# A change to a kernel

A Trainium2 kernel in Tile for eight cores. Each change is traced through the code before it is run; then its result is given, and at the end why.

## The inputs

From the reference program:

~~~python
kernel_name = 'mk_recurrent_d1_jaxref_r8_e57d2d'
~~~

The reference program's inputs, by name, type and shape, before any split over the cores:

~~~text
L0_attn_x: bfloat16 [1, 1024, 256]
L0_attn_Wq: bfloat16 [256, 256]
L0_attn_Wk: bfloat16 [256, 256]
L0_attn_Wv: bfloat16 [256, 256]
L0_attn_Wo: bfloat16 [256, 256]
L0_attn_lambda_q1: bfloat16 [16]
L0_attn_lambda_k1: bfloat16 [16]
L0_attn_lambda_q2: bfloat16 [16]
L0_attn_lambda_k2: bfloat16 [16]
L0_attn_g: bfloat16 [32]
L0_ffn_gate_w: bfloat16 [16, 256]
L0_ffn_expert_bias: bfloat16 [16]
L0_ffn_w1: bfloat16 [16, 256, 176]
L0_ffn_w2: bfloat16 [16, 176, 256]
L0_ffn_w3: bfloat16 [16, 256, 176]
L0_ffn_sw1: bfloat16 [256, 352]
L0_ffn_sw2: bfloat16 [352, 256]
L0_ffn_sw3: bfloat16 [256, 352]
~~~

## The kernel

This version passes the check below.

~~~python
import math
import concourse.bass as bass
from concourse import mybir
from concourse.libnrt import PhysicalAddress, logical_to_physical_core_id
from concourse.replica_groups import get_dma_mask_from_physical
F32 = mybir.dt.float32
BF = mybir.dt.bfloat16
ALU = mybir.AluOpType
ACTF = mybir.ActivationFunctionType
AX = mybir.AxisListType
ET = mybir.EngineType
LAMBDA_INIT = 0.8 - 0.6 * math.exp(-0.3 * 12)
EPS = 1e-5
NEG = -1.0e30
SAFE = 1e30
GROUPS = [list(range(8))]
SPIN = (15, 6, 6, 3)
def input_shard_spec():
    return {"L0_attn_x": (None, ("core_a", "core_b", "hbm"), None)}
def route_to_first(arm, r):
    first = arm.logical - arm.logical % 8
    dst = logical_to_physical_core_id(first, arm.node_id_4)
    mask = get_dma_mask_from_physical(logical_to_physical_core_id(first + r, arm.node_id_4), dst)
    return PhysicalAddress.from_phys(dst, node_id=arm.node_id_4), mask, bin(mask).count("1")
def kernel(tc, ins, outs):
    nc = tc.nc
    out = outs[0]
    ins = {k: v[tuple(slice(None) for _ in v.shape)] for k, v in ins.items()}
    x = ins["L0_attn_x"]
    V, A, T, G, S = nc.vector, nc.scalar, nc.tensor, nc.gpsimd, nc.sync
    with (
        tc.sbuf_pool(name="sb", bufs=1) as sb,
        tc.psum_pool(name="ps", bufs=1) as ps,
        tc.manual_schedule(engines={ET.PE, ET.Activation, ET.DVE, ET.Pool, ET.SP}),
    ):
        def tile(shape, dt, name, **kw):
            return sb.tile(shape, dt, name=name, **kw)
        def sm(name, dt=F32, n=512):
            return ps.tile([128, n], dt, tag="sm", bufs=3, name=name)
        def after(inst, dep, why):
            tc.add_manual_dep(inst.ins, dep.ins.name,
                              mybir.DependencyInfo(mybir.DependencyClass.Sync, mybir.DependencyReason.DATA),
                              reason=why)
        xo = tile([128, 256], BF, "xo")
        wq = tile([128, 2, 256], BF, "wq")
        wk = tile([128, 2, 256], BF, "wk")
        wv = tile([128, 2, 256], BF, "wv")
        gw = tile([16, 256], BF, "gw")
        biasb = tile([128, 16], BF, "biasb")
        w1 = tile([128, 4, 1424], BF, "w1")
        w3 = tile([128, 4, 1424], BF, "w3")
        sw1 = tile([128, 736], BF, "sw1")
        sw3 = tile([128, 736], BF, "sw3")
        w2b = tile([128, 16, 256], BF, "w2b")
        w2s = tile([128, 8, 256], BF, "w2s")
        cwb = tile([128, 16], BF, "cwb")
        cwT = tile([16, 128], BF, "cwT")
        CW = tile([128, 16, 128], BF, "CW")
        cwd = tc.dram_tile([16, 128], BF, name="cwd")
        sw2 = tile([128, 3, 256], BF, "sw2")
        wo = tile([128, 2, 256], BF, "wo")
        lamv = tile([128, 4, 16], BF, "lamv")
        gv = tile([128, 1], BF, "gv")
        ident = tile([128, 128], BF, "ident")
        ones = tile([128, 128], BF, "ones")
        epsc = tile([128, 1], F32, "epsc")
        expo = tile([128, 8], F32, "expo")
        warm = tile([128, 512], BF, "warm")
        every = [tile([128, 4, 256], BF, f"every{i}") for i in range(2)]
        srcQ = tile([128, 4, 128], BF, "srcQ")
        srcK = tile([128, 4, 128], BF, "srcK")
        srcV = tile([128, 8, 33], BF, "srcV")
        qa = tile([64, 8, 128], BF, "qa")
        ka = tile([64, 8, 128], BF, "ka")
        vA = tile([128, 8, 33], BF, "vA")
        os_ = tile([128, 8, 32], BF, "os_")
        orx = tile([128, 8, 32], BF, "orx")
        hT = tile([128, 27, 128], BF, "hT")
        def pk(name, e=None):
            s = ins[name] if e is None else ins[name][e]
            if e is None:
                return s.rearrange("(p k) c -> p k c", k=2)
            return s.rearrange("e (p k) c -> p e k c", k=2)
        def load4(g):
            e = slice(4 * g, 4 * g + 4)
            for t, n in ((w1, "L0_ffn_w1"), (w3, "L0_ffn_w3")):
                yield S.dma_start(out=t[:, g, 0:1408].rearrange("p (e k c) -> p e k c", e=4, k=2),
                                  in_=pk(n, e))
        S.dma_start(out=xo[:], in_=x[0])
        S.dma_start(out=wk[:], in_=pk("L0_attn_Wk"))
        S.dma_start(out=wq[:], in_=pk("L0_attn_Wq"))
        S.dma_start(out=gw[:], in_=ins["L0_ffn_gate_w"])
        S.dma_start(out=wv[:], in_=pk("L0_attn_Wv"))
        list(load4(0))
        S.dma_start(out=biasb[:], in_=ins["L0_ffn_expert_bias"].partition_broadcast(128))
        G1 = load4(1)
        next(G1)
        for i, n in enumerate(("q1", "k1", "q2", "k2")):
            S.dma_start(out=lamv[:, i, :], in_=ins["L0_attn_lambda_" + n].partition_broadcast(128))
        V.memset(warm[:], 0.0)
        V.memset(epsc[:], EPS)
        V.memset(expo[:], -0.5)
        rl16 = tile([128, 4, 2, 2], F32, "rl16")
        okl = tile([128, 32], BF, "okl")
        flag = tile([1, 1], mybir.dt.int32, "flag")
        sqs = [tile([128, 2, 33], F32, f"sq{i}") for i in range(2)]
        for t in sqs:
            V.memset(t[:, :, 32:33], 32.0 * EPS)
        for t in every:
            G.memset(t[:].rearrange("p r d -> p (r d)").bitcast(F32), 0.0)
        V.memset(srcK[:], 1.0)
        V.memset(srcV[:], 1.0)
        for t in (w1, w3):
            V.memset(t[:, :, 1408:], 0.0)
        for t in (sw1, sw3):
            V.memset(t[:, 704:], 0.0)
        V.memset(w2s[:].rearrange("p a b -> p (a b)").bitcast(F32), 0.0)
        G.memset(ident[:], 0.0)
        G.affine_select(out=ident[:], in_=ident[:], compare_op=ALU.not_equal, fill=1.0,
                        base=0, pattern=[[-1, 128]], channel_multiplier=1)
        G.memset(ones[:], 1.0)
        pw = ps.tile([128, 1024], F32, tag="sp", bufs=2, name="pw")
        def spin(n):
            for _ in range(n):
                T.matmul(pw[:, 0:128], lhsT=warm[:, 0:128], rhs=warm[:, 0:128], start=True, stop=True)
        spin(SPIN[0])
        with tc.collective(replica_groups=GROUPS, shared_outs=[qa[:], ka[:], vA[:]], sems=3) as cc:
            st = tile([128, 6], F32, "st")
            mv = tile([128, 2], F32, "mv")
            rstd = tile([128, 1], F32, "rstd")
            xn = tile([128, 256], BF, "xn")
            xoT = tile([128, 2, 128], BF, "xoT")
            xrT = tile([128, 2, 128], BF, "xrT")
            gT = tile([128, 2, 16], BF, "gT")
            wqp = tile([128, 2, 2, 128], BF, "wqp")
            wkp = tile([128, 2, 2, 128], BF, "wkp")
            junk = tile([128, 1], F32, "junk")
            A.activation(junk[:], epsc[:], ACTF.Sqrt, bias=epsc[:])
            for k in range(2):
                G.tensor_copy(wkp[:, k].rearrange("p s (h d) -> p s h d", h=8),
                              wk[:, k].rearrange("p (h s d) -> p s h d", h=8, s=2))
            prt = sm("prt", BF, 1024)
            for k in range(2):
                T.transpose(prt[:, 128 * k : 128 * k + 128], xo[:, k::2], ident[:])
            spin(SPIN[1])
            V.bn_stats(out=st[:], in_=xo[:])
            V.bn_aggr(out=mv[:], in_=st[:])
            A.copy(xrT[:], prt[:, 0:256].rearrange("p (k t) -> p k t", k=2))
            A.activation(rstd[:], mv[:, 1:2], ACTF.Sqrt, bias=epsc[:])
            V.reciprocal(rstd[:], rstd[:])
            for k in range(2):
                A.copy(wqp[:, k].rearrange("p s (h d) -> p s h d", h=8),
                       wq[:, k].rearrange("p (h s d) -> p s h d", h=8, s=2))
            V.tensor_scalar(out=xn[:], in0=xo[:], scalar1=mv[:, 0:1], scalar2=rstd[:],
                            op0=ALU.subtract, op1=ALU.mult)
            A.activation(junk[:], epsc[:], ACTF.Exp)
            pg = sm("pg", BF, 1024)
            for k in range(2):
                T.transpose(pg[:, 16 * k : 16 * k + 16], gw[:, k::2], ident[0:16, 0:16])
            A.copy(gT[:], pg[:, 0:32].rearrange("p (k e) -> p k e", k=2))
            spin(SPIN[2])
            pt = sm("pt", BF, 1024)
            for k in range(2):
                T.transpose(pt[:, 128 * k : 128 * k + 128], xn[:, k::2], ident[:])
            V.tensor_copy(xoT[:], pt[:, 0:256].rearrange("p (k t) -> p k t", k=2))
            spin(SPIN[3])
            pk_ = sm("pk_")
            pq_ = [ps.tile([128, 1024], F32, tag="sp", bufs=2, name="pq0"), sm("pq1")]
            for p, w in (((pk_, pk_), wkp), (pq_, wqp)):
                for i in range(2):
                    o0 = 128 * i if p[0] is p[1] else 0
                    for k in range(2):
                        T.matmul(p[i][:, o0 : o0 + 128], lhsT=w[:, k, i, :],
                                 rhs=xoT[:, k, :], start=(k == 0), stop=(k == 1))
            pv = sm("pv")
            for k in range(2):
                T.matmul(pv[:, 0:256], lhsT=xoT[:, k, :], rhs=wv[:, k, :], start=(k == 0), stop=(k == 1))
            for s in range(2):
                V.tensor_copy(srcK[:, 2 * s, :], pk_[:, 128 * s : 128 * s + 128])
                A.copy(srcQ[:, 2 * s, :], pq_[s][:, 0:128])
            for s in range(2):
                ecp = V.scalar_tensor_tensor(out=srcQ[:, 2 * s + 1, :], in0=srcK[:, 2 * s, :], scalar=-1.0,
                                             in1=pq_[s][:, 0:128], op0=ALU.mult, op1=ALU.mult)
            A.copy(srcV[:, :, 0:32], pv[:, 0:256].rearrange("p (h d) -> p h d", h=8))
            pat = "R (S a) c t -> S (c a) R t"
            ik = cc.remote_dma_broadcast_einops(ka[:], srcK[:], remote_sem=cc.sems[0], rearrange=pat)
            iq = cc.remote_dma_broadcast_einops(qa[:], srcQ[:], remote_sem=cc.sems[1], rearrange=pat)
            iv = cc.remote_dma_broadcast_einops(vA[:], srcV[:], remote_sem=cc.sems[2], rearrange="R p S f -> S p R f")
            cc.wait_inc(cc.sems[0], ik, acquire=[ka[:]])
            cc.wait_inc(cc.sems[1], iq, acquire=[qa[:]])
            cc.wait_inc(cc.sems[2], iv, acquire=[vA[:]])
        after(next(G1), ecp, "weights behind the exchange")
        list(load4(2))
        list(load4(3))
        pl = sm("pl")
        for k in range(2):
            T.matmul(pl[:, 0:16], lhsT=xrT[:, k, :], rhs=gT[:, k, :], start=(k == 0), stop=(k == 1))
        for k in range(2):
            T.matmul(pl[:, 16:32], lhsT=ones[:], rhs=gT[:, k, :], start=(k == 0), stop=(k == 1))
        lm = tile([128, 2, 16], F32, "lm")
        ls = tile([128, 2, 1], F32, "ls")
        nlam = tile([128, 1], F32, "nlam")
        gsc = tile([128, 1], F32, "gsc")
        wos = tile([128, 2, 256], BF, "wos")
        gsum = tile([128, 16], F32, "gsum")
        lg = tile([128, 16], F32, "lg")
        hr = tile([128, 1], F32, "hr")
        bias2 = tile([128, 16], F32, "bias2")
        th0 = tile([128, 16], F32, "th0")
        sc = tile([128, 16], F32, "sc")
        sel = tile([128, 16], F32, "sel")
        gs = tile([128, 8], F32, "gs")
        m8 = tile([128, 8], F32, "m8")
        gm = tile([128, 4], F32, "gm")
        mk = tile([128, 16], F32, "mk")
        m8b = tile([128, 8], F32, "m8b")
        cw = tile([128, 16], F32, "cw")
        cs_ = tile([128, 1], F32, "cs_")
        V.tensor_scalar(out=gsum[:], in0=pl[:, 16:32], scalar1=mv[:, 0:1], scalar2=None, op0=ALU.mult)
        V.tensor_scalar(out=hr[:], in0=rstd[:], scalar1=0.5, scalar2=None, op0=ALU.mult)
        V.tensor_tensor(out=lg[:], in0=pl[:, 0:16], in1=gsum[:], op=ALU.subtract)
        A.activation(th0[:], lg[:], ACTF.Tanh, scale=hr[:])
        V.tensor_scalar(out=bias2[:], in0=biasb[:], scalar1=2.0, scalar2=None, op0=ALU.mult)
        V.memset(gs[:], NEG)
        lv = lamv[:].rearrange("p (a b) d -> p a b d", b=2)
        V.tensor_mul(lm[:], lv[:, :, 0, :], lv[:, :, 1, :])
        sel4 = sel[:].rearrange("p (g e) -> p g e", g=4)
        def route(i):
            if i == 0:
                V.tensor_add(sel[:], th0[:], bias2[:])
                V.tensor_scalar(out=sc[:], in0=th0[:], scalar1=1.0, scalar2=None, op0=ALU.add)
            elif i == 1:
                V.tensor_reduce(out=gs[:, 0:4], in_=sel4, axis=AX.X, op=ALU.max)
                V.tensor_reduce(out=ls[:], in_=lm[:], axis=AX.X, op=ALU.add)
            elif i == 2:
                V.max(out=m8[:], in_=gs[:])
            elif i == 3:
                V.tensor_scalar(out=gm[:], in0=gs[:, 0:4], scalar1=m8[:, 1:2], scalar2=NEG, op0=ALU.is_lt, op1=ALU.mult)
            elif i == 4:
                V.tensor_tensor(out=mk[:].rearrange("p (g e) -> p g e", g=4), in0=sel4,
                                in1=gm[:].unsqueeze(2).to_broadcast([128, 4, 4]), op=ALU.add)
            elif i == 5:
                V.max(out=m8b[:], in_=mk[:])
            elif i == 6:
                V.scalar_tensor_tensor(out=cw[:], in0=mk[:], scalar=m8b[:, 3:4], in1=sc[:], op0=ALU.is_ge, op1=ALU.mult,
                                       accum_out=cs_[:])
            elif i == 7:
                V.reciprocal(cs_[:], cs_[:])
            else:
                V.tensor_scalar(out=cwb[:], in0=cw[:], scalar1=cs_[:], scalar2=0.5, op0=ALU.mult, op1=ALU.mult)
        PA, U = {}, {}
        CH = {g: (4 * g, 4) for g in range(4)}
        CH.update({4: (16, 4), 5: (20, 4), 6: (24, 3)})
        def ffn_mm(g, half):
            pp = sm(("pa", "pb")[half])
            PA[g, half] = pp
            w, sw = ((w1, sw1), (w3, sw3))[half]
            for c in range(CH[g][1]):
                cs = slice(128 * c, 128 * c + 128)
                for k in range(2):
                    parts = [(0, 128)] if g not in (4, 5) else [(0, 64), (64, 64)]
                    for n, (p0, m) in enumerate(parts):
                        if g < 4:
                            lhsT = w[:, g, 352 * c + 176 * k :][:, 0:128]
                        elif g < 6:
                            e = 8 * (g - 4) + 2 * c + n
                            lhsT = w[:, e // 4, 352 * (e % 4) + 176 * k + 128 :][:, 0:64]
                        else:
                            lhsT = sw[:, 352 * k + 128 * c :][:, 0:128]
                        T.matmul(pp[p0 : p0 + m, cs], lhsT=lhsT, rhs=xoT[:, k, :], start=(k == 0), stop=(k == 1))
        TH, UU, B = {}, {}, {}
        def ffn_tanh(g):
            n = 128 * CH[g][1]
            TH[g] = tile([128, 512], BF, "th", tag="th", bufs=7)
            A.activation(TH[g][:, 0:n], PA[g, 0][:, 0:n], ACTF.Tanh, scale=0.5)
        def ffn_evac(g):
            n = 128 * CH[g][1]
            B[g] = tile([128, 512], BF, "bs", tag="bs", bufs=7)
            A.copy(B[g][:, 0:n], PA[g, 1][:, 0:n])
        def ffn_u(g):
            n = 128 * CH[g][1]
            UU[g] = tile([128, 512], BF, "u", tag="u", bufs=7)
            V.scalar_tensor_tensor(out=UU[g][:, 0:n], in0=TH[g][:, 0:n], scalar=1.0, in1=PA[g, 0][:, 0:n],
                                   op0=ALU.add, op1=ALU.mult)
        def ffn_h(g):
            c0, nc_ = CH[g]
            n = 128 * nc_
            h = hT[:, c0 : c0 + nc_, :].rearrange("p k t -> p (k t)")
            b = B.get(g, PA[g, 1])
            if g < 6:
                V.tensor_tensor(out=h, in0=UU[g][:, 0:n], in1=b[:, 0:n], op=ALU.mult)
            else:
                V.scalar_tensor_tensor(out=h, in0=UU[g][:, 0:n], scalar=0.5, in1=b[:, 0:n], op0=ALU.mult, op1=ALU.mult)
        def ffn_gate(g, n, eng):
            c0, nc_ = CH[g]
            if g < 4:
                h = hT[:, c0 : c0 + 4, :]
                w = CW[:, c0 : c0 + 4, :]
            else:
                r = slice(64 * n, 64 * n + 64)
                h = hT[r, c0 : c0 + 4, :]
                w = CW[r, 8 * (g - 4) + n : 8 * (g - 4) + 8 : 2, :]
            eng.tensor_tensor(out=h, in0=h, in1=w, op=ALU.mult)
        PCT = []
        def pct():
            PCT.append(sm("pct", BF, 1024))
            T.transpose(PCT[0][0:16, 0:128], cwb[:], ident[:])
        def late_loads():
            S.dma_start(out=cwd[:], in_=cwT[:])
            for t, n in ((sw1, "L0_ffn_sw1"), (sw3, "L0_ffn_sw3")):
                S.dma_start(out=t[:, 0:704].rearrange("p (k c) -> p k c", k=2), in_=pk(n))
            S.dma_start(out=wo[:], in_=ins["L0_attn_Wo"].rearrange("(k p) c -> p k c", p=128))
            for i in range(4):
                S.dma_start(out=gv[32 * i : 32 * i + 32, :], in_=ins["L0_attn_g"].unsqueeze(1))
            w2i = ins["L0_ffn_w2"]
            S.dma_start(out=CW[:].rearrange("p e t -> p (e t)"),
                        in_=cwd[:].rearrange("e t -> (e t)").partition_broadcast(128))
            S.dma_start(out=w2b[:, 0:8], in_=w2i[0:8, 0:128].rearrange("e p d -> p e d"))
            S.dma_start(out=w2b[:, 8:16], in_=w2i[8:16, 0:128].rearrange("e p d -> p e d"))
            for n in range(2):
                S.dma_start(out=w2s[64 * n : 64 * n + 48], in_=w2i[n::2, 128:176].rearrange("e p d -> p e d"))
            S.dma_start(out=sw2[:, 0:2], in_=ins["L0_ffn_sw2"][0:256].rearrange("(k p) d -> p k d", p=128))
            S.dma_start(out=sw2[0:96, 2], in_=ins["L0_ffn_sw2"][256:352])
        def nlam_():
            V.tensor_scalar(out=nlam[:], in0=ls[:, 1, :], scalar1=ls[:, 0, :], scalar2=-LAMBDA_INIT,
                            op0=ALU.subtract, op1=ALU.add)
        def g_part():
            V.tensor_scalar(out=gsc[:], in0=gv[:], scalar1=0.5 * math.sqrt(32.0) * (1.0 - LAMBDA_INIT), scalar2=None, op0=ALU.mult)
        units = []
        for q in range(4):
            units.append((q, q))
            units += [(q, i) for i in range(q)]
        SP, P, O = {}, {}, {}
        O2 = ps.tile([128, 512], F32, tag="O", bufs=1, name="O2")
        def scores(u, n=0):
            q, i = units[u]
            sp = ps.tile([128, 2, 512], F32, tag="sp", bufs=2, name="sp")
            SP[u] = sp
            for _ in range(n):
                T.matmul(sp[:, 0, 0:128], lhsT=warm[:, 0:128], rhs=warm[:, 0:128], start=True, stop=True)
            for b in range(2):
                kb = 2 * i + b
                t0, n = (2 * q, 256) if not (q == i and b == 1) else (2 * q + 1, 128)
                for s in range(2):
                    r = slice(32 * s, 32 * s + 32)
                    T.matmul(sp[:, s, 256 * b : 256 * b + n], lhsT=ka[r, kb, :],
                             rhs=qa[r, t0 : t0 + n // 128, :], start=True, stop=True, skip_group_check=True)
        def expo_(u):
            q, i = units[u]
            p = tile([128, 2, 512], BF, "P", tag="P", bufs=10)
            P[u] = p
            w = 384 if q == i else 512
            A.activation(p[:, :, 0:w], SP[u][:, :, 0:w], ACTF.Exp, scale=0.25)
        def diag(u):
            q, i = units[u]
            p = P[u]
            d = p[:].rearrange("p s (b c) -> p s b c", b=2)[:, :, :, 0:128]
            G.affine_select(out=d, in_=d, compare_op=ALU.is_ge, fill=0.0, base=0,
                            pattern=[[0, 2], [0, 2], [1, 128]], channel_multiplier=-1)
        seen = {}
        def pvmul(u):
            q, i = units[u]
            seen[q] = seen.get(q, 0) + 1
            first, last = seen[q] == 1, seen[q] == q + 1
            if first:
                O[q] = O2[:, 256 * (q % 2) : 256 * (q % 2) + 132].rearrange("p (a b c) -> p a b c", a=2, b=2)
            todo = [(s, b, j) for s in range(2) for b in range(2) for j in range(2) if not (i == q and b == 1 and j == 0)]
            for n, (s, b, j) in enumerate(todo):
                c = 256 * b + 128 * (j if not (i == q and b == 1) else 0)
                T.matmul(O[q][:, j, s, :], lhsT=P[u][:, s, c : c + 128], rhs=vA[:, 2 * i + b, :],
                         start=(first and n == 0), stop=(last and n == len(todo) - 1), skip_group_check=True)
        def post(q):
            o = O[q]
            rl = rl16[:, q].unsqueeze(3)
            on = tile([128, 2, 2, 32], F32, "on", tag="on", bufs=4)
            od = tile([128, 2, 32], F32, "od", tag="od", bufs=4)
            sq = sqs[q % 2]
            ms = tile([128, 2], F32, "ms", tag="ms", bufs=4)
            V.reciprocal(rl, o[:, :, :, 32:33])
            yield
            V.tensor_tensor(out=on[:].rearrange("p a b c -> p (a b) c"), in0=o[:, :, :, 0:32].rearrange("p a b c -> p (a b) c"),
                            in1=rl.rearrange("p a b c -> p (a b) c").to_broadcast([128, 4, 32]), op=ALU.mult)
            yield
            V.scalar_tensor_tensor(out=od[:], in0=on[:, :, 1, :], scalar=nlam[:], in1=on[:, :, 0, :], op0=ALU.mult, op1=ALU.add)
            yield
            V.tensor_mul(sq[:, :, 0:32], od[:], od[:])
            yield
            V.tensor_reduce(out=ms[:], in_=sq[:], axis=AX.X, op=ALU.add)
            yield
            G.tensor_tensor(out=ms[:], in0=ms[:], in1=expo[:, 0:2], op=ALU.pow)
            yield
            V.tensor_tensor(out=os_[:, 2 * q : 2 * q + 2, :], in0=od[:],
                            in1=ms[:].unsqueeze(2).to_broadcast([128, 2, 32]), op=ALU.mult)
            yield
        def ymul(ks, first=False, last=False):
            for n, k in enumerate(ks):
                m = 128 if k != 26 else 96
                r = w2b[:, k, :] if k < 16 else (w2s[:, k - 16, :] if k < 24 else sw2[0:m, k - 24, :])
                T.matmul(Y[0][:, 0:256], lhsT=hT[0:m, k, :], rhs=r, start=first and n == 0,
                         stop=last and n == len(ks) - 1, skip_group_check=True)
        Y = []
        def guard():
            engines = [ET.PE, ET.Activation, ET.DVE, ET.Pool]
            rv = nc.values_load(flag[0:1, 0:1], engines=engines,
                                skip_runtime_bounds_check_because="only compared with a constant")
            with tc.If(rv < 128, preferred_fallthrough_block=True):
                cmask = tile([128, 128], F32, "cmask")
                selm = tile([64, 1], F32, "selm")
                NMb = tile([128, 8, 64], BF, "NMb")
                G.memset(cmask[:], 0.0)
                G.affine_select(out=cmask[:], in_=cmask[:], compare_op=ALU.is_ge, fill=NEG,
                                base=0, pattern=[[-1, 128]], channel_multiplier=1)
                V.memset(selm[:], 0.0)
                for s in range(2):
                    V.memset(selm[32 * s : 32 * s + 16], 1.0)
                V.memset(NMb[:].rearrange("p j c -> p (j c)").bitcast(F32), 0.0)
                def bank(name, dt=F32, n=1024):
                    return ps.tile([128, n], dt, tag="sp", bufs=2, name=name)
                for s in range(2):
                    for j in range(8):
                        n = 128 * (j + 1)
                        r = slice(32 * s, 32 * s + 16)
                        sp = bank("spf")
                        for c in range(0, n, 512):
                            w = min(512, n - c)
                            T.matmul(sp[:, c : c + w], lhsT=qa[r, j, :], rhs=ka[r, c // 128 : (c + w) // 128, :],
                                     start=True, stop=True)
                        V.tensor_tensor(out=sp[:, n - 128 : n], in0=sp[:, n - 128 : n], in1=cmask[:], op=ALU.add)
                        V.tensor_reduce(out=NMb[:, j, 32 * s + 16 : 32 * s + 17], in_=sp[:, 0:n], axis=AX.X,
                                        op=ALU.max, negate=True)
                px = bank("px")
                for j in range(8):
                    T.matmul(px[0:64, 128 * j : 128 * j + 128], lhsT=NMb[:, j, :], rhs=ident[:], start=True, stop=True)
                for c in range(2):
                    qh = qa[:, 4 * c : 4 * c + 4, :].rearrange("p j t -> p (j t)")
                    V.scalar_tensor_tensor(out=qh, in0=qh, scalar=selm[:], in1=px[0:64, 512 * c : 512 * c + 512],
                                           op0=ALU.mult, op1=ALU.add)
                on2 = tile([128, 2, 8, 32], F32, "on2")
                rl2 = tile([128, 8, 1], F32, "rl2")
                for s in range(2):
                    r = slice(32 * s, 32 * s + 32)
                    ot = bank("ot")
                    for kb in range(8):
                        for c in range(kb // 4, 2):
                            t0 = max(kb, 4 * c)
                            n = 512 * (c + 1) - 128 * t0
                            sp = bank("spf")
                            T.matmul(sp[:, 0:n], lhsT=ka[r, kb, :], rhs=qa[r, t0 : 4 * c + 4, :], start=True, stop=True)
                            p = tile([128, 512], BF, "P2", tag="P2", bufs=2)
                            A.activation(p[:, 0:n], sp[:, 0:n], ACTF.Exp, scale=0.25)
                            if t0 == kb:
                                G.affine_select(out=p[:, 0:128], in_=p[:, 0:128], compare_op=ALU.is_ge, fill=0.0, base=0,
                                                pattern=[[1, 128]], channel_multiplier=-1)
                            T.matmul(ot[0:33, 128 * t0 : 512 * (c + 1)], lhsT=vA[:, kb, :], rhs=p[:, 0:n],
                                     start=kb == 0, stop=kb == 4 * c + 3, skip_group_check=True)
                    oc = tile([33, 1024], BF, "oc", tag="oc", bufs=2)
                    A.copy(oc[:], ot[0:33, :])
                    tp = bank("tp", BF, 2048)
                    for j in range(8):
                        T.transpose(tp[:, 256 * j : 256 * j + 33], oc[:, 128 * j : 128 * j + 128], ident[0:33, 0:33])
                    t3 = tp[:].rearrange("p (j c) -> p j c", j=8)
                    V.reciprocal(rl2[:], t3[:, :, 32:33])
                    V.tensor_tensor(out=on2[:, s], in0=t3[:, :, 0:32], in1=rl2[:].to_broadcast([128, 8, 32]), op=ALU.mult)
                sq2 = tile([128, 8, 33], F32, "sq2")
                ms2 = tile([128, 8], F32, "ms2")
                V.memset(sq2[:, :, 32:33], 32.0 * EPS)
                V.scalar_tensor_tensor(out=on2[:, 0], in0=on2[:, 1], scalar=nlam[:], in1=on2[:, 0], op0=ALU.mult, op1=ALU.add)
                V.tensor_mul(sq2[:, :, 0:32], on2[:, 0], on2[:, 0])
                V.tensor_reduce(out=ms2[:], in_=sq2[:], axis=AX.X, op=ALU.add)
                G.tensor_tensor(out=ms2[:], in0=ms2[:], in1=expo[:], op=ALU.pow)
                V.tensor_tensor(out=os_[:], in0=on2[:, 0], in1=ms2[:].unsqueeze(2).to_broadcast([128, 8, 32]), op=ALU.mult)
        ON_POOL = ('GT1_0', 'GT3_0', 'GT4_0', 'GT4_1', )
        ORDER = (
            "MA0 MB0 TH0 MA4 EV0 U0 SC0 TH4 SC5 R0 MA1 R1 EX5 R2 R3 R4 H0 TH1 MB1 U4 EX0 R5 MB4 R6 R7 EV1 R8 "
            "SC2 SE0 U1 LS SC4 EX2 PCT H1 MA2 NL CT H4 PV0 EX4 SC1 RL0 MB2 ON0 TH2 OD0 MA3 SQ0 EX1 MS0 U2 SC3 "
            "PW0 TH3 SC7 EX3 SE1 MA6 U3 PV2 EX7 OS0 PV1 SE3 SC6 GS RL1 PV5 ON1 EX6 PV3 OD1 PV4 SQ1 SC9 TH6 RL2 "
            "SE6 MS1 EV2 PV7 U6 SC8 PW1 EX9 H2 MB6 ON2 GT1_0 OD2 EX8 PV9 SQ2 OS1 MB3 MS2 H6 PW2 PV8 GT2_0 EV3 "
            "MB5 GT0_0 GT4_0 OS2 PV6 H3 MA5 EV5 RL3 ON3 GT3_0 YA Y0 TH5 OD3 BD Y2 SQ3 MS3 U5 FM Y1 PW3 FC Y6 "
            "H5 Y3 OS3 GT5_1 GT5_0"
        )
        ORDER2 = (
            "GT4_1 Y5 WS Y4"
        )
        with tc.collective(replica_groups=GROUPS, shared_outs=[orx[:]], sems=1) as cc:
            FM = []
            posts = [post(q) for q in range(4)]
            ny = [0]
            def step(n):
                k, i = n[:2], n[2:]
                if n == "PCT":
                    pct()
                elif n == "CT":
                    V.tensor_copy(cwT[:], PCT[0][0:16, 0:128])
                    late_loads()
                elif n == "LS":
                    A.activation(ls[:], ls[:], ACTF.Exp)
                elif n == "NL":
                    nlam_()
                elif n == "GS":
                    g_part()
                elif n == "WS":
                    V.tensor_scalar(out=wos[:], in0=wo[:], scalar1=gsc[:], scalar2=None, op0=ALU.mult)
                elif n == "BD":
                    V.tensor_scalar(out=okl[:, 0:16], in0=rl16[:].rearrange("p q a b -> p (q a b)"),
                                    scalar1=1.0 / SAFE, scalar2=None, op0=ALU.is_ge)
                    V.tensor_scalar(out=okl[:, 16:32], in0=rl16[:].rearrange("p q a b -> p (q a b)"),
                                    scalar1=SAFE, scalar2=None, op0=ALU.is_le)
                elif n == "FM":
                    FM.append(sm("pf"))
                    T.matmul(FM[0][0:1, 0:32], lhsT=ones[:, 0:1], rhs=okl[:], start=True, stop=True)
                elif n == "FC":
                    V.tensor_reduce(out=flag[:], in_=FM[0][0:1, 0:32], axis=AX.X, op=ALU.min)
                elif n == "YA":
                    Y.append(sm("py"))
                elif k == "GT":
                    g, m = i.split("_")
                    ffn_gate(int(g), int(m), G if n in ON_POOL else V)
                elif n[0] == "Y":
                    g = int(n[1:])
                    ny[0] += 1
                    ymul(range(CH[g][0], CH[g][0] + CH[g][1]), first=ny[0] == 1, last=ny[0] == 7)
                elif n[0] == "U":
                    ffn_u(int(n[1:]))
                elif n[0] == "H":
                    ffn_h(int(n[1:]))
                elif k in ("RL", "ON", "OD", "SQ", "MS", "PW", "OS"):
                    next(posts[int(i)])
                elif n[0] == "R":
                    route(int(n[1:]))
                else:
                    i = int(i)
                    {"SC": scores, "EX": expo_, "SE": diag, "PV": pvmul, "TH": ffn_tanh, "EV": ffn_evac,
                     "MA": lambda g: ffn_mm(g, 0), "MB": lambda g: ffn_mm(g, 1)}[k](i)
            for n in ORDER.split():
                step(n)
            guard()
            for n in ORDER2.split():
                step(n)
            (recv,) = cc.sems
            inc = cc.remote_dma_broadcast_einops(orx[:], os_[:], remote_sem=recv, rearrange="R p S f -> S p R f")
            py = Y[0]
            cc.wait_inc(recv, inc, acquire=[orx[:]])
        tg = tile([128, 256], F32, "tg")
        gg = tile([128, 256], F32, "gg")
        A.activation(tg[:], py[:, 0:256], ACTF.Tanh, scale=0.5)
        V.scalar_tensor_tensor(out=gg[:], in0=tg[:], scalar=1.0, in1=py[:, 0:256], op0=ALU.add, op1=ALU.mult)
        with tc.collective(replica_groups=GROUPS, shared_outs=[t[:] for t in every], sems=2) as cc:
            po = sm("po", BF, 1024)
            of = orx[:].rearrange("p r f -> p (r f)")
            oT = tile([128, 2, 128], BF, "oT")
            for k in range(2):
                T.transpose(po[:, 128 * k : 128 * k + 128], of[:, 128 * k : 128 * k + 128], ident[:])
            V.tensor_copy(oT[:], po[:, 0:256].rearrange("p (k t) -> p k t", k=2))
            psx = ps.tile([128, 512], F32, tag="sp", bufs=2, name="psx")
            for k in range(2):
                T.matmul(psx[:, 0:256], lhsT=oT[:, k, :], rhs=wos[:, k, :], start=(k == 0), stop=(k == 1))
            fin = tile([128, 256], BF, "fin")
            sg = tile([128, 256], BF, "sg")
            V.tensor_tensor(out=sg[:], in0=psx[:, 0:256], in1=gg[:], op=ALU.mult)
            V.tensor_add(fin[:], sg[:], xo[:])
            for arm in tc.SwitchCoreId([ET.Pool]):
                me = arm.logical % 8
                to, mask, _ = route_to_first(arm, me)
                cc.remote_dma(every[me // 4][:, me % 4, :], fin[:], remote_sem=cc.sems[me // 4],
                              pid=to.pnc, routing_id=to.rid, dma_engine_mask=mask)
                if me == 0:
                    for i in range(2):
                        total = sum(route_to_first(arm, 4 * i + r)[2] for r in range(4))
                        cc.wait_inc(cc.sems[i], total, acquire=[every[i][:]])
        orow = out[0].rearrange("(i r p) d -> i p r d", i=2, p=128)
        for i in range(2):
            S.dma_start(out=orow[i], in_=every[i][:])
~~~

## The check

Each version is built for the chip and then run in the instruction-level simulator with its race detector on. The run must end, and the outputs must be finite and agree with the reference within bounds. A version can fail by a data race, a semaphore race, a deadlock, NaN or inf, wrong values, a read of memory that it has not written, or a refusal by the build. The simulator fills memory that was never written with NaN and refuses most reads of bytes that still belong to an earlier tile. Tile gives a tile its slot at its first write; tiles of one tag take their slots in the order in which the code first writes them, while other ready work may be reordered; a deadlock over slots is found when the kernel is built.

## Change 1, to the kernel above

~~~diff
--- before.py
+++ after.py
@@ -15,6 +15,7 @@
 SAFE = 1e30
 GROUPS = [list(range(8))]
 SPIN = (15, 6, 6, 3)
+SILU = ()
 def input_shard_spec():
     return {"L0_attn_x": (None, ("core_a", "core_b", "hbm"), None)}
 def route_to_first(arm, r):
@@ -55,7 +56,7 @@
         w2s = tile([128, 8, 256], BF, "w2s")
         cwb = tile([128, 16], BF, "cwb")
         cwT = tile([16, 128], BF, "cwT")
-        CW = tile([128, 16, 128], BF, "CW")
+        CW = [tile([128, 8, 128], BF, f"CW{i}") for i in range(2)]
         cwd = tc.dram_tile([16, 128], BF, name="cwd")
         sw2 = tile([128, 3, 256], BF, "sw2")
         wo = tile([128, 2, 256], BF, "wo")
@@ -86,15 +87,16 @@
             for t, n in ((w1, "L0_ffn_w1"), (w3, "L0_ffn_w3")):
                 yield S.dma_start(out=t[:, g, 0:1408].rearrange("p (e k c) -> p e k c", e=4, k=2),
                                   in_=pk(n, e))
+        L0, L1, L2, L3 = (load4(g) for g in range(4))
         S.dma_start(out=xo[:], in_=x[0])
         S.dma_start(out=wk[:], in_=pk("L0_attn_Wk"))
         S.dma_start(out=wq[:], in_=pk("L0_attn_Wq"))
+        S.dma_start(out=wv[:], in_=pk("L0_attn_Wv"))
+        next(L0)
         S.dma_start(out=gw[:], in_=ins["L0_ffn_gate_w"])
-        S.dma_start(out=wv[:], in_=pk("L0_attn_Wv"))
-        list(load4(0))
+        next(L0)
         S.dma_start(out=biasb[:], in_=ins["L0_ffn_expert_bias"].partition_broadcast(128))
-        G1 = load4(1)
-        next(G1)
+        next(L1)
         for i, n in enumerate(("q1", "k1", "q2", "k2")):
             S.dma_start(out=lamv[:, i, :], in_=ins["L0_attn_lambda_" + n].partition_broadcast(128))
         V.memset(warm[:], 0.0)
@@ -106,8 +108,6 @@
         sqs = [tile([128, 2, 33], F32, f"sq{i}") for i in range(2)]
         for t in sqs:
             V.memset(t[:, :, 32:33], 32.0 * EPS)
-        for t in every:
-            G.memset(t[:].rearrange("p r d -> p (r d)").bitcast(F32), 0.0)
         V.memset(srcK[:], 1.0)
         V.memset(srcV[:], 1.0)
         for t in (w1, w3):
@@ -154,10 +154,6 @@
             V.tensor_scalar(out=xn[:], in0=xo[:], scalar1=mv[:, 0:1], scalar2=rstd[:],
                             op0=ALU.subtract, op1=ALU.mult)
             A.activation(junk[:], epsc[:], ACTF.Exp)
-            pg = sm("pg", BF, 1024)
-            for k in range(2):
-                T.transpose(pg[:, 16 * k : 16 * k + 16], gw[:, k::2], ident[0:16, 0:16])
-            A.copy(gT[:], pg[:, 0:32].rearrange("p (k e) -> p k e", k=2))
             spin(SPIN[2])
             pt = sm("pt", BF, 1024)
             for k in range(2):
@@ -172,15 +168,19 @@
                     for k in range(2):
                         T.matmul(p[i][:, o0 : o0 + 128], lhsT=w[:, k, i, :],
                                  rhs=xoT[:, k, :], start=(k == 0), stop=(k == 1))
-            pv = sm("pv")
+            pv = ps.tile([128, 1024], F32, tag="sp", bufs=2, name="pv")
             for k in range(2):
                 T.matmul(pv[:, 0:256], lhsT=xoT[:, k, :], rhs=wv[:, k, :], start=(k == 0), stop=(k == 1))
+            pg = sm("pg", BF, 1024)
+            for k in range(2):
+                T.transpose(pg[:, 16 * k : 16 * k + 16], gw[:, k::2], ident[0:16, 0:16])
             for s in range(2):
                 V.tensor_copy(srcK[:, 2 * s, :], pk_[:, 128 * s : 128 * s + 128])
                 A.copy(srcQ[:, 2 * s, :], pq_[s][:, 0:128])
             for s in range(2):
                 ecp = V.scalar_tensor_tensor(out=srcQ[:, 2 * s + 1, :], in0=srcK[:, 2 * s, :], scalar=-1.0,
                                              in1=pq_[s][:, 0:128], op0=ALU.mult, op1=ALU.mult)
+            A.copy(gT[:], pg[:, 0:32].rearrange("p (k e) -> p k e", k=2))
             A.copy(srcV[:, :, 0:32], pv[:, 0:256].rearrange("p (h d) -> p h d", h=8))
             pat = "R (S a) c t -> S (c a) R t"
             ik = cc.remote_dma_broadcast_einops(ka[:], srcK[:], remote_sem=cc.sems[0], rearrange=pat)
@@ -189,10 +189,12 @@
             cc.wait_inc(cc.sems[0], ik, acquire=[ka[:]])
             cc.wait_inc(cc.sems[1], iq, acquire=[qa[:]])
             cc.wait_inc(cc.sems[2], iv, acquire=[vA[:]])
-        after(next(G1), ecp, "weights behind the exchange")
-        list(load4(2))
-        list(load4(3))
-        pl = sm("pl")
+        after(next(L1), ecp, "weights behind the exchange")
+        list(L2)
+        for i in range(4):
+            S.dma_start(out=gv[32 * i : 32 * i + 32, :], in_=ins["L0_attn_g"].unsqueeze(1))
+        O2 = ps.tile([128, 512], F32, tag="O", bufs=1, name="O2")
+        pl = O2
         for k in range(2):
             T.matmul(pl[:, 0:16], lhsT=xrT[:, k, :], rhs=gT[:, k, :], start=(k == 0), stop=(k == 1))
         for k in range(2):
@@ -223,7 +225,8 @@
         V.tensor_scalar(out=bias2[:], in0=biasb[:], scalar1=2.0, scalar2=None, op0=ALU.mult)
         V.memset(gs[:], NEG)
         lv = lamv[:].rearrange("p (a b) d -> p a b d", b=2)
-        V.tensor_mul(lm[:], lv[:, :, 0, :], lv[:, :, 1, :])
+        for t in every:
+            G.memset(t[:].rearrange("p r d -> p (r d)").bitcast(F32), 0.0)
         sel4 = sel[:].rearrange("p (g e) -> p g e", g=4)
         def route(i):
             if i == 0:
@@ -231,7 +234,6 @@
                 V.tensor_scalar(out=sc[:], in0=th0[:], scalar1=1.0, scalar2=None, op0=ALU.add)
             elif i == 1:
                 V.tensor_reduce(out=gs[:, 0:4], in_=sel4, axis=AX.X, op=ALU.max)
-                V.tensor_reduce(out=ls[:], in_=lm[:], axis=AX.X, op=ALU.add)
             elif i == 2:
                 V.max(out=m8[:], in_=gs[:])
             elif i == 3:
@@ -247,7 +249,7 @@
             elif i == 7:
                 V.reciprocal(cs_[:], cs_[:])
             else:
-                V.tensor_scalar(out=cwb[:], in0=cw[:], scalar1=cs_[:], scalar2=0.5, op0=ALU.mult, op1=ALU.mult)
+                V.tensor_scalar(out=cwb[:], in0=cw[:], scalar1=cs_[:], scalar2=None, op0=ALU.mult)
         PA, U = {}, {}
         CH = {g: (4 * g, 4) for g in range(4)}
         CH.update({4: (16, 4), 5: (20, 4), 6: (24, 3)})
@@ -272,11 +274,18 @@
         def ffn_tanh(g):
             n = 128 * CH[g][1]
             TH[g] = tile([128, 512], BF, "th", tag="th", bufs=7)
-            A.activation(TH[g][:, 0:n], PA[g, 0][:, 0:n], ACTF.Tanh, scale=0.5)
+            if g in SILU:
+                A.activation(TH[g][:, 0:n], PA[g, 0][:, 0:n], ACTF.Silu)
+                UU[g] = TH[g]
+            else:
+                A.activation(TH[g][:, 0:n], PA[g, 0][:, 0:n], ACTF.Tanh, scale=0.5)
         def ffn_evac(g):
             n = 128 * CH[g][1]
             B[g] = tile([128, 512], BF, "bs", tag="bs", bufs=7)
-            A.copy(B[g][:, 0:n], PA[g, 1][:, 0:n])
+            if g in SILU:
+                A.copy(B[g][:, 0:n], PA[g, 1][:, 0:n])
+            else:
+                A.activation(B[g][:, 0:n], PA[g, 1][:, 0:n], ACTF.Copy, scale=0.5)
         def ffn_u(g):
             n = 128 * CH[g][1]
             UU[g] = tile([128, 512], BF, "u", tag="u", bufs=7)
@@ -287,7 +296,7 @@
             n = 128 * nc_
             h = hT[:, c0 : c0 + nc_, :].rearrange("p k t -> p (k t)")
             b = B.get(g, PA[g, 1])
-            if g < 6:
+            if g in SILU or g in B:
                 V.tensor_tensor(out=h, in0=UU[g][:, 0:n], in1=b[:, 0:n], op=ALU.mult)
             else:
                 V.scalar_tensor_tensor(out=h, in0=UU[g][:, 0:n], scalar=0.5, in1=b[:, 0:n], op0=ALU.mult, op1=ALU.mult)
@@ -295,27 +304,27 @@
             c0, nc_ = CH[g]
             if g < 4:
                 h = hT[:, c0 : c0 + 4, :]
-                w = CW[:, c0 : c0 + 4, :]
+                w = CW[g // 2][:, c0 % 8 : c0 % 8 + 4, :]
             else:
                 r = slice(64 * n, 64 * n + 64)
                 h = hT[r, c0 : c0 + 4, :]
-                w = CW[r, 8 * (g - 4) + n : 8 * (g - 4) + 8 : 2, :]
+                w = CW[g - 4][r, n:8:2, :]
             eng.tensor_tensor(out=h, in0=h, in1=w, op=ALU.mult)
         PCT = []
         def pct():
             PCT.append(sm("pct", BF, 1024))
             T.transpose(PCT[0][0:16, 0:128], cwb[:], ident[:])
         def late_loads():
+            w2i = ins["L0_ffn_w2"]
             S.dma_start(out=cwd[:], in_=cwT[:])
+            list(L3)
+            for i in range(2):
+                S.dma_start(out=CW[i][:].rearrange("p e t -> p (e t)"),
+                            in_=cwd[8 * i : 8 * i + 8].rearrange("e t -> (e t)").partition_broadcast(128))
             for t, n in ((sw1, "L0_ffn_sw1"), (sw3, "L0_ffn_sw3")):
                 S.dma_start(out=t[:, 0:704].rearrange("p (k c) -> p k c", k=2), in_=pk(n))
+            S.dma_start(out=w2b[:, 0:8], in_=w2i[0:8, 0:128].rearrange("e p d -> p e d"))
             S.dma_start(out=wo[:], in_=ins["L0_attn_Wo"].rearrange("(k p) c -> p k c", p=128))
-            for i in range(4):
-                S.dma_start(out=gv[32 * i : 32 * i + 32, :], in_=ins["L0_attn_g"].unsqueeze(1))
-            w2i = ins["L0_ffn_w2"]
-            S.dma_start(out=CW[:].rearrange("p e t -> p (e t)"),
-                        in_=cwd[:].rearrange("e t -> (e t)").partition_broadcast(128))
-            S.dma_start(out=w2b[:, 0:8], in_=w2i[0:8, 0:128].rearrange("e p d -> p e d"))
             S.dma_start(out=w2b[:, 8:16], in_=w2i[8:16, 0:128].rearrange("e p d -> p e d"))
             for n in range(2):
                 S.dma_start(out=w2s[64 * n : 64 * n + 48], in_=w2i[n::2, 128:176].rearrange("e p d -> p e d"))
@@ -325,13 +334,12 @@
             V.tensor_scalar(out=nlam[:], in0=ls[:, 1, :], scalar1=ls[:, 0, :], scalar2=-LAMBDA_INIT,
                             op0=ALU.subtract, op1=ALU.add)
         def g_part():
-            V.tensor_scalar(out=gsc[:], in0=gv[:], scalar1=0.5 * math.sqrt(32.0) * (1.0 - LAMBDA_INIT), scalar2=None, op0=ALU.mult)
+            V.tensor_scalar(out=gsc[:], in0=gv[:], scalar1=math.sqrt(32.0) * (1.0 - LAMBDA_INIT), scalar2=None, op0=ALU.mult)
         units = []
         for q in range(4):
             units.append((q, q))
             units += [(q, i) for i in range(q)]
         SP, P, O = {}, {}, {}
-        O2 = ps.tile([128, 512], F32, tag="O", bufs=1, name="O2")
         def scores(u, n=0):
             q, i = units[u]
             sp = ps.tile([128, 2, 512], F32, tag="sp", bufs=2, name="sp")
@@ -469,17 +477,18 @@
                 V.tensor_reduce(out=ms2[:], in_=sq2[:], axis=AX.X, op=ALU.add)
                 G.tensor_tensor(out=ms2[:], in0=ms2[:], in1=expo[:], op=ALU.pow)
                 V.tensor_tensor(out=os_[:], in0=on2[:, 0], in1=ms2[:].unsqueeze(2).to_broadcast([128, 8, 32]), op=ALU.mult)
-        ON_POOL = ('GT1_0', 'GT3_0', 'GT4_0', 'GT4_1', )
+                A.activation(junk[:], epsc[:], ACTF.Silu)
+        ON_POOL = ('GT0_0', 'GT4_0', 'GT5_0', 'WS', )
         ORDER = (
-            "MA0 MB0 TH0 MA4 EV0 U0 SC0 TH4 SC5 R0 MA1 R1 EX5 R2 R3 R4 H0 TH1 MB1 U4 EX0 R5 MB4 R6 R7 EV1 R8 "
-            "SC2 SE0 U1 LS SC4 EX2 PCT H1 MA2 NL CT H4 PV0 EX4 SC1 RL0 MB2 ON0 TH2 OD0 MA3 SQ0 EX1 MS0 U2 SC3 "
-            "PW0 TH3 SC7 EX3 SE1 MA6 U3 PV2 EX7 OS0 PV1 SE3 SC6 GS RL1 PV5 ON1 EX6 PV3 OD1 PV4 SQ1 SC9 TH6 RL2 "
-            "SE6 MS1 EV2 PV7 U6 SC8 PW1 EX9 H2 MB6 ON2 GT1_0 OD2 EX8 PV9 SQ2 OS1 MB3 MS2 H6 PW2 PV8 GT2_0 EV3 "
-            "MB5 GT0_0 GT4_0 OS2 PV6 H3 MA5 EV5 RL3 ON3 GT3_0 YA Y0 TH5 OD3 BD Y2 SQ3 MS3 U5 FM Y1 PW3 FC Y6 "
-            "H5 Y3 OS3 GT5_1 GT5_0"
+            "MA0 MB0 EV0 MA4 R0 R1 TH0 SC0 R2 R3 TH4 SC1 R4 U0 EX0 MA1 H0 EX1 U4 SE0 MB1 TH1 R5 SE1 SC2 R6 R7 "
+            "SC6 R8 U1 EX2 PCT PV0 CT MA2 H1 EX6 PV2 GS RL0 SC3 TH2 ON0 SE6 LM PV1 LR MB4 U2 LS EX3 SC9 RL1 NL "
+            "EV4 ON1 SC4 SE3 OD0 EX9 MB2 SQ0 MS0 OD1 PW0 PV3 SQ1 EX4 MA5 MS1 H2 PW1 SC8 TH5 OS0 H4 PV4 OS1 EX8 "
+            "SC5 U5 GT4_0 MA3 GT4_1 EX5 MB5 GT2_0 GT0_0 GT1_0 SC7 TH3 H5 PV5 EX7 MB6 RL2 GT5_0 PV6 ON2 PV8 EV6 "
+            "OD2 PV9 U3 PV7 RL3 MB3 BD WS ON3 SQ2 FM MA6 EV3 MS2 FC OD3 PW2 TH6 SQ3 YA Y0 MS3 U6 Y2 OS2 Y1 H3 "
+            "OS3 Y4 Y6 Y3 Y5"
         )
         ORDER2 = (
-            "GT4_1 Y5 WS Y4"
+            "PW3 H6 GT3_0 GT5_1"
         )
         with tc.collective(replica_groups=GROUPS, shared_outs=[orx[:]], sems=1) as cc:
             FM = []
@@ -492,6 +501,12 @@
                 elif n == "CT":
                     V.tensor_copy(cwT[:], PCT[0][0:16, 0:128])
                     late_loads()
+                elif n == "LM":
+                    V.tensor_mul(lm[:], lv[:, :, 0, :], lv[:, :, 1, :])
+                elif n == "LR":
+                    V.tensor_reduce(out=ls[:], in_=lm[:], axis=AX.X, op=ALU.add)
+                elif n == "TL":
+                    A.activation(junk[:], epsc[:], ACTF.Silu)
                 elif n == "LS":
                     A.activation(ls[:], ls[:], ACTF.Exp)
                 elif n == "NL":
@@ -499,7 +514,7 @@
                 elif n == "GS":
                     g_part()
                 elif n == "WS":
-                    V.tensor_scalar(out=wos[:], in0=wo[:], scalar1=gsc[:], scalar2=None, op0=ALU.mult)
+                    (G if n in ON_POOL else V).tensor_scalar(out=wos[:], in0=wo[:], scalar1=gsc[:], scalar2=None, op0=ALU.mult)
                 elif n == "BD":
                     V.tensor_scalar(out=okl[:, 0:16], in0=rl16[:].rearrange("p q a b -> p (q a b)"),
                                     scalar1=1.0 / SAFE, scalar2=None, op0=ALU.is_ge)
@@ -540,10 +555,8 @@
             inc = cc.remote_dma_broadcast_einops(orx[:], os_[:], remote_sem=recv, rearrange="R p S f -> S p R f")
             py = Y[0]
             cc.wait_inc(recv, inc, acquire=[orx[:]])
-        tg = tile([128, 256], F32, "tg")
         gg = tile([128, 256], F32, "gg")
-        A.activation(tg[:], py[:, 0:256], ACTF.Tanh, scale=0.5)
-        V.scalar_tensor_tensor(out=gg[:], in0=tg[:], scalar=1.0, in1=py[:, 0:256], op0=ALU.add, op1=ALU.mult)
+        A.activation(gg[:], py[:, 0:256], ACTF.Silu)
         with tc.collective(replica_groups=GROUPS, shared_outs=[t[:] for t in every], sems=2) as cc:
             po = sm("po", BF, 1024)
             of = orx[:].rearrange("p r f -> p (r f)")
~~~

### Trace

1. The diff, hunk by hunk.
   - `SILU = ()` is added.
   - `CW` becomes two [128,8,128] tiles.
   - The loads become generators `L0..L3`, and `wv` and `gw` change places.
   - The `every` memsets move behind the first collective.
   - `pg` moves behind `pv`, and `pv` moves from tag `sm` to tag `sp`.
   - `O2` is created early and `pl = O2`. `gv` is loaded early.
   - `lm` and `ls` become steps LM and LR.
   - The 0.5 leaves `cwb` and `gsc`. `ffn_evac` scales by 0.5, and `ffn_h` chooses by `g in B`.
   - `ffn_gate` indexes the two `CW` tiles. `late_loads` is reordered and takes `L3`.
   - A Silu on `junk` is added in `guard`. `ON_POOL`, `ORDER` and `ORDER2` are rewritten, and WS may run on Pool.
   - The final gate becomes one Silu activation.

2. Space. `CW` keeps the same bytes and `tg` goes away. PSUM holds `sm` 3 banks, `sp` 2 x 2 banks and `O` 1 bank, 8 in all, as before.

3. `pv` in `sp`. The tag order is `pw`, `pq0`, `pv`, then SC0. `pw` is last written by `spin(SPIN[3])`, which precedes `pv`. SC0 needs `pq0`, which the `srcQ` copies and `ecp` read earlier in the code. SC1 needs `pv`, read by `A.copy(srcV...)`, also earlier. This closes.

4. `pl = O2`. Columns 0:32 are read by the `gsum` and `lg` operations, both before PV0 in the code. PV0 writes with `start=True`, and the tile dependency orders it after those reads. This closes.

5. Do the three `sm` slots deadlock under the fixed engine order?
   - `pa0`, `pb0`, `pa4` fill them. EV0 frees `pb0` and U0 frees `pa0`, both before MA1. U4 frees `pa4` before MB1.
   - PCT finds `pb1` live only. MA2 comes after CT with `pb1` live. MB4 finds `pa2` live, H1 being past.
   - MB2 comes after U2 and EV4. MA5 finds `pb2` live. MA3 comes after H2 and U5. MB5 finds `pa3` live.
   - MB6 comes after H5 with `pa3` live. MB3 comes after U3 and EV6. FM finds `pb3` live. MA6 finds `pb3` and `pf`, which makes three with itself.
   - `py`, first written at Y0, comes after EV3 and FC with `pa6` live.
   No allocation waits on a later release.

6. `sp` slots. SC2 follows EX0, SC6 follows EX1, SC3 follows EX2 and EX6, SC9 follows EX3, and SC4 runs with unit 9 live. SC8 follows EX4 and EX9, SC5 follows EX8, SC7 follows EX5. This closes.

7. Accumulation groups in `O2`. As the Trainium skill's PSUM page states, a `first_mm` clears the bits of the whole bank on the quadrants written.
   - The q=0 group is PV0 alone. The q=1 group is PV2, PV1, finished before PV3.
   - The q=2 group is PV3, PV4, PV5, finished before PV6, the first of q=3, which continues PV8, PV9, PV7.
   - ON0 precedes PV3 and ON1 precedes PV6, so each half has been read before reuse.
   No group is open when another starts.

8. Scale factors. With EV the 0.5 is in `B`; without EV it is in the `scalar_tensor_tensor` of `ffn_h`. `cwb` drops its 0.5 to match. `gg` was 2·silu(py) and is now silu(py), while `gsc` drops its 0.5. Consistent. `B.get(g, PA[g, 1])` evaluates `PA[g, 1]` at once; every MBg precedes its Hg.

9. `CW` indices. g=3 gives `CW[1][:, 4:8]`, and g=5, n=1 gives `CW[1][64:128, 1:8:2]`, four experts. Correct.

10. Loads. `L3` is issued at CT, before MA3 and before MA5, whose `e // 4` is 2 or 3. MA4 needs groups 0 and 1, both already issued. `sw1` is issued before MA6. LM, LR, LS and NL come in that order, and NL precedes OD0. GS precedes WS. WS on Pool touches SBUF only.

11. `every` memset moved. The remote writes into it belong to the third collective, behind this core's own `os_` broadcast of the second, and that collective declares `every` as shared. Nothing printed shows a peer writing early. This closes as far as the printed lines go.

12. `post(3)` in the new order. The suspicion is that OS3 precedes PW3. `next(posts[int(i)])` ignores the name, so OS3 issues the `pow` and PW3, in `ORDER2`, issues the `os_` multiply. Plain values are right. On the guarded path PW3 would overwrite `os_[:, 6:8]` after `guard()` had written the safe result; that matters only if the flag is below 128.

13. The Y steps against their producers. `ORDER` ends `Y4 Y6 Y3 Y5`, and `ORDER2` is `PW3 H6 GT3_0 GT5_1`.
   - Y6 calls `ymul(range(24, 27))`, which reads `hT[0:m, k, :]` for k = 24, 25, 26.
   - The only writer of those chunks is H6: `h = hT[:, c0 : c0 + nc_, :]` with c0 = 24. H6 appears once, in `ORDER2`, after `guard()`.
   - `hT` has no memset, and the gates touch chunks 0 to 23 only.
   Could dependency tracking put H6 first? It follows code order, so Y6 precedes H6 and H6 waits for Y6 as a write after a read. On every schedule the PE therefore reads three chunks of `hT` that were never written.

14. The other pairs.
   - Y3 reads chunks 12:16 after H3 but before GT3_0, so routed group 3 enters `py` without its weights.
   - Y5 reads chunks 20:24 after GT5_0 but before GT5_1, so partitions 64:128 enter unweighted.
   - Y4 follows both GT4 steps. Y0, Y1 and Y2 follow their gates.
   The two faults would be wrong values, but both Y steps are issued after Y6. The unwritten chunks are NaN, and the matmul of Y6 would carry them into all of `py`, then `gg` and the output.

15. Weighing. Steps 5 to 7 give no deadlock and no bank problem ahead of Y6. Step 13 is certain on every schedule and comes before the ungated groups of step 14. The overwrite of step 12 depends on data. The forecast is a failure by a read of `hT[:, 24:27]` that nothing has written, with NaN in the output as its consequence.

Verdict before the run: it reads memory that it has not written, or goes out of bounds (chance of passing: 2 in 100).

### Result

The version read memory that it had not written, or went out of bounds.

~~~text
concourse.bass_interp.WorkerFailure: Worker process crashed during simulation: 1 (exit code 1), 2 (exit code 1), 3 (exit code 1), 4 (exit code 1), 5 (exit code 1), 6 (exit code 1), 7 (exit code 1), 8 (exit code 1)
Worker 1 raised RuntimeError: Attempt to read data for sbuf tensor hT_140 (id: 41) accessed memory that's uninitialized
(The other workers' errors are in this exception's `raised`, and on stderr.)
~~~

## Trying a fix

Step 13 found it: the message's uninitialized `hT_140` is `hT`, whose chunks 24 to 26 Y6 reads before H6 in `ORDER2`. A repair puts each producer before its reader; the late GT3_0 and GT5_1 of step 14 need the same, and for step 12 the last step of `post(3)` has to precede `guard()`.

~~~diff
--- before.py
+++ after.py
@@ -486,8 +486,8 @@
             "SC5 U5 GT4_0 MA3 GT4_1 EX5 MB5 GT2_0 GT0_0 GT1_0 SC7 TH3 H5 PV5 EX7 MB6 RL2 GT5_0 PV6 ON2 PV8 EV6 "
             "OD2 PV9 U3 PV7 RL3 MB3 BD WS ON3 SQ2 FM MA6 EV3 MS2 FC OD3 PW2 TH6 SQ3 YA Y0 MS3 U6 Y2 OS2 Y1 H3 "
-            "OS3 Y4 Y6 Y3 Y5"
+            "PW3 H6 GT3_0 OS3 Y4 GT5_1"
         )
         ORDER2 = (
-            "PW3 H6 GT3_0 GT5_1"
+            "Y6 Y3 Y5"
         )
         with tc.collective(replica_groups=GROUPS, shared_outs=[orx[:]], sems=1) as cc:
~~~

Every Y step now follows its H and gate steps, and both last steps of `post(3)` precede `guard()`. Seven Y steps remain, so `first` and `last` hold. `py` stays open over the guard, which allocates only `sp` banks; H6 finds U6 and EV6 done, and no new slot is needed. A hidden fault could lie in the moved `every` memsets, the Silu activations or the multiply on Pool, but the traced order shows none. Chance of passing: 85 in 100.

The patched version passed the check.

The run bears out the order fault that the message reports: each Y step now finds its chunks written, and the check passes. The patch cures the fault and keeps the rest of the change. It gives up the place of Y6, Y3 and Y5 ahead of `guard()`. The late GT3_0 and GT5_1 and the PW3/OS3 swap were not tested alone, no run shows that the guarded path was taken, and nothing was run on a chip.

## Why change 1 failed

The rule that decides the case is that dependencies follow the code's order: outside run-time loops and critical sections, a write that the code places after a read of the same bytes of a tile is held behind that read and cannot supply its data. It comes from step 13 and the code, and the message bears it out. Before the change, U6 and H6 stood ahead of Y6, GT3_0 ahead of Y3, and both GT5 steps ahead of Y5.

A chip would be harmed (not run): the matmul would add products of leftover SBUF bytes into `py`, and routed chunks would enter without their expert weights.

The trace in hindsight. Step 13 decided it, by setting Y6 against its only producer H6. The `sm` slots of step 5, the `sp` order of step 6, the `O2` groups of step 7 and the gate order of step 14 hold on a recount. Step 15's "NaN in the output as its consequence" was never reached, since the read itself raised the error. Step 11 rested partly on unprinted builder behaviour; the patched version keeps the moved `every` memsets and raised no race. The doubt of step 12 is gone from the patched order: the last `next` of `post(3)`, which issues the `os_` multiply, now comes before `guard()`, so the guarded result is the last write of `os_[:, 6:8]`.

To carry over. When a change permutes a string of step names in a hand-ordered kernel, pair each consumer step with every producer of the chunks it reads (here Yg with Hg and all GTg), across both strings. Also recheck what a step after a conditional block overwrites.
